# A change to a kernel

A Trainium2 kernel in Tile for eight cores. Each change is traced through the code before it is run; then its result is given, and at the end why.

## The inputs

From the reference program:

~~~python
kernel_name = 'mk_flamingo_gated_d1_seqx_r4_33f162'
~~~

The reference program's inputs, by name, type and shape, before any split over the cores:

~~~text
x: bfloat16 [4, 512, 512]
ctx_1024: bfloat16 [4, 512, 256]
g_xattn: bfloat16 [1]
g_ffn: bfloat16 [1]
L0_xattn_in_proj_w: bfloat16 [512, 256]
L0_xattn_conv_w: bfloat16 [512, 4]
L0_xattn_conv_b: bfloat16 [512]
L0_xattn_x_proj_w: bfloat16 [48, 512]
L0_xattn_dt_proj_w: bfloat16 [512, 16]
L0_xattn_dt_proj_b: bfloat16 [512]
L0_xattn_A_log: bfloat16 [512, 16]
L0_xattn_D: bfloat16 [512]
L0_ffn_w1: bfloat16 [2048, 512]
L0_ffn_g1: bfloat16 [512]
L0_ffn_w2: bfloat16 [2048, 512]
L0_ffn_g2: bfloat16 [512]
L0_ffn_w3: bfloat16 [512, 2048]
L0_ffn_g3: bfloat16 [2048]
~~~

## The kernel

This version passes the check below.

~~~python
import concourse.bass as bass
import concourse.tile as tile
from concourse import mybir
from concourse.kernels.custom_comms.operand import DstId, remote_transfer
from concourse.replica_groups import crosses_d2d, dma_engine_bitmask_d2d
from concourse.libnrt import PhysicalAddress, logical_to_physical_core_id
F32 = mybir.dt.float32
BF16 = mybir.dt.bfloat16
F16 = mybir.dt.float16
ALU = mybir.AluOpType
ACT = mybir.ActivationFunctionType
AX = mybir.AxisListType
ROUND16 = 1536.0
ATANH_HALF = 0.5493061443340549
BATCH = ("core_a", "core_b")
ALL = ("core_a", "core_b", "hbm")
def input_shard_spec():
    return {
        "x": (BATCH, None, None),
        "ctx_1024": (BATCH, None, None),
        "L0_xattn_dt_proj_w": ("hbm", None),
        "L0_xattn_dt_proj_b": ("hbm",),
        "L0_xattn_A_log": ("hbm", None),
        "L0_xattn_D": ("hbm",),
        "L0_ffn_w1": (ALL, None),
        "L0_ffn_w2": (ALL, None),
        "L0_ffn_w3": (None, ALL),
    }
def _arms(tc):
    for arm in tc.SwitchCoreId([mybir.EngineType.Pool], n=256):
        rank = arm.logical % 8
        base = arm.logical - rank
        def phys_of(r, base=base, arm=arm):
            return PhysicalAddress.from_phys(logical_to_physical_core_id(base + r, arm.node_id_4, trn_type="TRN2"))
        yield arm, rank, phys_of
def kernel(tc, ins, outs):
    nc = tc.nc
    with (
        tc.sbuf_pool(name="const", bufs=1) as cp,
        tc.sbuf_pool(name="work", bufs=2) as wp,
        tc.tile_pool(name="dram", bufs=1, space=bass.MemoryType.DRAM) as dp,
        tc.psum_pool(name="ps", bufs=2) as pp,
    ):
        wall = cp.tile([128, 8, 2048], BF16, name="wall")
        wdown = cp.tile([128, 8, 1024], BF16, name="wdown")
        srecv = cp.tile([1, 8, 4], F32, name="srecv")
        xr = [cp.tile([128, 2, 256], F32, name=f"xr{t}") for t in range(2)]
        og = [cp.tile([128, 8, n], BF16, name=f"og{t}") for t, n in enumerate((512, 256, 256))]
        with tc.collective(
            replica_groups=[list(range(8))],
            shared_outs=[wall[:], wdown[:], srecv[:], xr[0][:], xr[1][:], og[0][:], og[1][:], og[2][:]],
            sems=8,
        ) as cc:
            _body(tc, nc, ins, outs, cp, wp, dp, pp, cc, wall, wdown, srecv, xr, og)
def _body(tc, nc, ins, outs, cp, wp, dp, pp, cc, wall, wdown, srecv, xr, og):
    qcm = tc.sbuf_pool(name="pro", bufs=1)
    qp = qcm.__enter__()
    V, S, G, T, Y = nc.vector, nc.scalar, nc.gpsimd, nc.tensor, nc.sync
    ident = cp.tile([128, 128], BF16, name="ident")
    V.memset(ident[:], 0.0)
    G.affine_select(out=ident[:], in_=ident[:], compare_op=ALU.not_equal, fill=1.0, base=0, pattern=[[-1, 128]], channel_multiplier=1)
    ctx = qp.tile([128, 4, 256], BF16, name="ctx")
    win = qp.tile([128, 4, 256], BF16, name="win")
    cw = qp.tile([128, 4, 4], BF16, name="cw")
    alog = qp.tile([128, 2, 16], BF16, name="alog")
    xw = qp.tile([48, 512], BF16, name="xw")
    cb = qp.tile([128, 4], BF16, name="cb")
    dtw = qp.tile([128, 2, 16], BF16, name="dtw")
    dtb = qp.tile([128, 2], BF16, name="dtb")
    xz = qp.tile([128, 2, 512], BF16, name="xz")
    gsc = qp.tile([128, 2], BF16, name="gsc")
    dsk = qp.tile([128, 2], BF16, name="dsk")
    wf = [qp.tile([128, 2, 512] if i < 2 else [128, 4, 256], BF16, name=f"wf{i}") for i in range(3)]
    with tc.manual_schedule(engines={mybir.EngineType.SP, mybir.EngineType.Activation, mybir.EngineType.Pool}):
        Y.dma_start(out=ctx[:], in_=ins["ctx_1024"][0].rearrange("(t p) d -> p t d", p=128))
        S.dma_start(out=win[:], in_=ins["L0_xattn_in_proj_w"].rearrange("(t p) d -> p t d", p=128))
        G.dma_start(out=alog[:], in_=ins["L0_xattn_A_log"].rearrange("(t p) n -> p t n", p=128))
        Y.dma_start(out=cb[:], in_=ins["L0_xattn_conv_b"].rearrange("(t p) -> p t", p=128), allow_slow_non_contiguous=True)
        G.dma_start(out=cw[:], in_=ins["L0_xattn_conv_w"].rearrange("(t p) k -> p t k", p=128))
        S.dma_start(out=xw[:], in_=ins["L0_xattn_x_proj_w"][:, :])
        Y.dma_start(out=wf[0][:], in_=ins["L0_ffn_w1"].rearrange("(t p) d -> p t d", p=128))
        Y.dma_start(out=wf[1][:], in_=ins["L0_ffn_w2"].rearrange("(t p) d -> p t d", p=128))
        S.dma_start(out=dtw[:], in_=ins["L0_xattn_dt_proj_w"].rearrange("(t p) r -> p t r", p=128))
        Y.dma_start(out=dtb[:], in_=ins["L0_xattn_dt_proj_b"].rearrange("(t p) -> p t", p=128), allow_slow_non_contiguous=True)
        Y.dma_start(out=wf[2][:], in_=ins["L0_ffn_w3"].rearrange("(t p) d -> p t d", p=128))
        G.dma_start(out=gsc[:, 0:1], in_=ins["g_xattn"][:].partition_broadcast(128))
        G.dma_start(out=gsc[:, 1:2], in_=ins["g_ffn"][:].partition_broadcast(128))
    pid = Y.partition_id()
    h = Y.snap(pid & 1)
    hv = V.snap(V.partition_id() & 1)
    Y.dma_start(out=xz[:], in_=ins["x"][0, bass.ds(h * 256, 256), :].rearrange("(t p) d -> p t d", p=128))
    Y.dma_start(out=dsk[:], in_=ins["L0_xattn_D"].rearrange("(t p) -> p t", p=128), allow_slow_non_contiguous=True)
    zer = qp.tile([128, 512], BF16, name="zer")
    V.memset(zer[:], 0.0)
    xin = qp.tile([128, 4, 515], BF16, name="xin")
    V.memset(xin[:, :, 0:3], 0.0)
    onec = cp.tile([128, 1], F32, name="onec")
    V.memset(onec[:], 1.0)
    oner = cp.tile([1, 128], F32, name="oner")
    V.memset(oner[:], 1.0)
    big = cp.tile([128, 2], BF16, name="big")
    V.memset(big[:], 30000.0)
    mhalf = cp.tile([128, 2], F32, name="mhalf")
    V.memset(mhalf[:], -0.5)
    r16 = cp.tile([128, 1], F32, name="r16")
    V.memset(r16[:], -ROUND16)
    zcol = cp.tile([128, 1], F32, name="zcol")
    V.memset(zcol[:], 0.0)
    zsil = cp.tile([128, 1], F32, name="zsil")
    p16 = cp.tile([128, 1], F32, name="p16")
    V.memset(p16[:], ROUND16)
    wsum = qp.tile([128, 4], F32, name="wsum")
    V.memset(wsum[:], 0.0)
    halves = (slice(0, 256), slice(256, 512))
    am = cp.tile([128, 2, 16], F32, name="am")
    ctxT = qp.tile([128, 2, 512], BF16, name="ctxT")
    winT = qp.tile([128, 2, 512], BF16, name="winT")
    dcw = qp.tile([128, 4, 4, 128], BF16, name="dcw")
    cbf = cp.tile([128, 4], F32, name="cbf")
    dtbf = cp.tile([128, 2], F32, name="dtbf")
    dskf = cp.tile([128, 2], F32, name="dskf")
    dD = cp.tile([128, 2, 128], BF16, name="dD")
    u = qp.tile([128, 4, 512], BF16, name="u")
    uo = cp.tile([128, 2, 512], BF16, name="uo")
    tg = cp.tile([128, 2], F32, name="tg")
    zs = cp.tile([128, 2, 512], F32, name="zs")
    xwT = qp.tile([128, 4, 48], BF16, name="xwT")
    dtwT = qp.tile([16, 2, 128], BF16, name="dtwT")
    xd = cp.tile([48, 512], BF16, name="xd")
    cdram = dp.tile([16, 512], BF16, name="cdram")
    cbc = cp.tile([128, 16, 512], BF16, name="cbc")
    delta = cp.tile([128, 2, 512], BF16, name="delta")
    du = qp.tile([128, 2, 512], BF16, name="du")
    bT = cp.tile([128, 4, 48], BF16, name="bT")
    duT = cp.tile([128, 4, 256], BF16, name="duT")
    dB = cp.tile([128, 4, 16, 128], BF16, name="dB")
    dA_diag = cp.tile([128, 2, 16, 128], BF16, name="dA_diag")
    d0 = cp.tile([128, 2, 16], F32, name="d0")
    junk = qp.tile([128, 1024], BF16, name="junk")
    zst = [[wp.tile([128, n], F32, name=f"z{nm}{i}", bufs=1) for nm, n in (("s", 6), ("m", 2), ("v", 1), ("r", 1), ("b", 1))] for i in range(2)]
    wsl = qp.tile([1, 4], F32, name="wsl")
    stot = qp.tile([1, 4], F32, name="stot")
    hident = cp.tile([128, 128], BF16, name="hident")
    identh = cp.tile([128, 128], F16, name="identh")
    identf = cp.tile([128, 128], F32, name="identf")
    V.tensor_scalar(hident[:], ident[:], 0.5, None, op0=ALU.mult)
    V.tensor_copy(identh[:], ident[:])
    V.tensor_copy(identf[:], ident[:])
    wps = pp.tile([128, 512], F32, name="ps_warm", tag="y", bufs=1)
    def warm(n):
        for _ in range(n):
            T.matmul(wps[:], lhsT=zer[:, 0:128], rhs=zer[:], start=True, stop=True)
    def diag(out, vec, w):
        G.affine_select(
            out=out, in_=vec.unsqueeze(2).to_broadcast([128, w, 128]),
            compare_op=ALU.is_equal, fill=0.0, base=0, pattern=[[0, w], [-1, 128]], channel_multiplier=1,
        )
    def diagb(hf, parts):
        for ns in parts:
            for t in (2 * hf, 2 * hf + 1):
                diag(dB[:, t, ns, :], bT[:, t, 16 + ns.start : 16 + ns.stop], ns.stop - ns.start)
    def zstats(i):
        st, mv, ve, rs, nb = zst[i]
        V.bn_stats(st[:], xz[:, i, :])
        V.bn_aggr(mv[:], st[:])
        V.tensor_scalar(ve[:], mv[:, 1:2], 1e-5, None, op0=ALU.add)
        G.tensor_tensor(rs[:], ve[:], mhalf[:, 0:1], op=ALU.pow)
    def znb(i):
        st, mv, ve, rs, nb = zst[i]
        V.tensor_scalar(nb[:], mv[:, 0:1], rs[:], -1.0, op0=ALU.mult, op1=ALU.mult)
    def zgate(i):
        st, mv, ve, rs, nb = zst[i]
        S.activation(zs[:, i, :], xz[:, i, :], ACT.Silu, bias=nb[:], scale=rs[:])
    E = mybir.EngineType
    with tc.manual_schedule(engines={E.PE, E.DVE, E.Activation, E.Pool}):
        S.activation(am[:], alog[:], ACT.Exp)
        S.activation(tg[:, 0:1], onec[:], ACT.Silu)
        S.activation(tg[:], gsc[:], ACT.Tanh)
        warm(7)
        for t in range(4):
            diag(dcw[:, t, :, :], cw[:, t, :], 4)
        cps = [pp.tile([128, 512], BF16, name="ps_cT", tag="xp") for k in range(2)]
        for k in range(2):
            for t in range(4):
                T.transpose(cps[k][:, t * 128 : t * 128 + 128], ctx[:, t, k * 128 : k * 128 + 128], ident[:])
            V.tensor_copy(ctxT[:, k, :], cps[k][:])
        nps = [pp.tile([128, 512], BF16, name="ps_wT", tag="ad") for k in range(2)]
        for k in range(2):
            for t in range(4):
                T.transpose(nps[k][:, t * 128 : t * 128 + 128], win[:, t, k * 128 : k * 128 + 128], ident[:])
            V.tensor_copy(winT[:, k, :], nps[k][:])
        for i in range(2):
            S.activation(junk[:], wf[i][:].rearrange("p a b -> p (a b)"), ACT.Abs, accum_out=wsum[:, i : i + 1])
        V.tensor_copy(cbf[:], cb[:])
        xwps = pp.tile([128, 4, 48], BF16, name="ps_xwT", tag="tr", bufs=1)
        for t in range(4):
            T.transpose(xwps[:, t, :], xw[:, t * 128 : t * 128 + 128], ident[0:48, 0:48])
        dtps = pp.tile([16, 2, 128], BF16, name="ps_dtT", tag="up", bufs=2)
        for t in range(2):
            T.transpose(dtps[:, t, :], dtw[:, t, :], ident[:])
        warm(2)
        def in_proj(t):
            ps = pp.tile([128, 512], F32, name="ps_in", tag="xp")
            for k in range(2):
                T.matmul(ps[:], lhsT=winT[:, k, t * 128 : t * 128 + 128], rhs=ctxT[:, k, :], start=(k == 0), stop=(k == 1))
            V.tensor_copy(xin[:, t, 3:515], ps[:])
        def conv(t):
            ps2 = pp.tile([128, 512], F32, name="ps_cv", tag="ad")
            for k in range(4):
                T.matmul(ps2[:], lhsT=dcw[:, t, k, :], rhs=xin[:, t, k : k + 512], start=(k == 0), stop=(k == 3))
            S.activation(u[:, t, :], ps2[:], ACT.Silu, bias=cbf[:, t : t + 1])
        in_proj(0)
        in_proj(1)
        V.tensor_copy(xwT[:], xwps[:])
        in_proj(2)
        conv(0)
        zstats(0)
        in_proj(3)
        zstats(1)
        conv(1)
        znb(0)
        znb(1)
        zgate(0)
        diag(dA_diag[:, 0, :, :], am[:, 0, :], 16)
        V.tensor_reduce(wsum[:, 2:3], wf[2][:].rearrange("p a b -> p (a b)"), axis=AX.X, op=ALU.add, apply_absolute_value=True)
        conv(2)
        wps1 = pp.tile([128, 4], F32, name="ps_ws", tag="up", bufs=2)
        T.matmul(wps1[0:1, :], lhsT=onec[:], rhs=wsum[:], start=True, stop=True)
        V.tensor_copy(wsl[:], wps1[0:1, :])
        inc = cc.remote_dma_broadcast_einops(srecv[:], wsl[:], remote_sem=cc.sems[0], repeat="R p c -> S p R c")
        cc.wait_inc(cc.sems[0], inc, acquire=[srecv[:]], expected_ns=5000)
        zgate(1)
        conv(3)
        diag(dA_diag[:, 1, :, :], am[:, 1, :], 16)
        for t in (1, 2):
            G.memset(og[t][:], 0.0)
        V.memset(og[0][:, 4:8, :], 0.0)
        V.tensor_copy(dtwT[:], dtps[:])
        V.tensor_copy(dtbf[:], dtb[:])
        V.memset(og[0][:, 0:4, :], 0.0)
        xps = pp.tile([48, 512], F32, name="ps_xd", tag="up", bufs=2)
        for t in range(4):
            T.matmul(xps[:], lhsT=xwT[:, t, :], rhs=u[:, t, :], start=(t == 0), stop=(t == 3))
        for hf in range(2):
            V.tensor_copy(xd[:, halves[hf]], xps[:, halves[hf]])
            Y.dma_start(out=cdram[:, halves[hf]], in_=xd[32:48, halves[hf]])
        V.tensor_copy(uo[:], u[:, bass.ds(hv * 2, 2), :])
        for ns, hf in ((slice(0, 4), 0), (slice(4, 16), 0), (slice(0, 16), 1)):
            Y.dma_start(out=cbc[:, ns, halves[hf]], in_=cdram[ns, halves[hf]].partition_broadcast(128))
        bpss = []
        for hf in range(2):
            for t in range(2):
                ps = pp.tile([128, 256], F32, name="ps_dt", tag=("xp", "up")[hf], bufs=2)
                T.matmul(ps[:], lhsT=dtwT[:, t, :], rhs=xd[0:16, halves[hf]], start=True, stop=True)
                S.activation(delta[:, t, halves[hf]], ps[:], ACT.Softplus, bias=dtbf[:, t : t + 1])
            if hf == 0:
                bps = pp.tile([128, 4, 48], BF16, name="ps_bT", tag="tr", bufs=1)
                for t in range(4):
                    T.transpose(bps[:, t, :], xd[:, t * 128 : t * 128 + 128], ident[0:48, 0:48])
                V.tensor_copy(bT[:], bps[:])
                diagb(0, (slice(0, 2), slice(2, 4), slice(4, 8)))
        V.tensor_reduce(stot[:], srecv[:].rearrange("p r c -> p c r"), axis=AX.X, op=ALU.add)
    def du_transpose(hf):
        for t in range(2):
            V.tensor_tensor(du[:, t, halves[hf]], delta[:, t, halves[hf]], uo[:, t, halves[hf]], op=ALU.mult)
        dps = pp.tile([128, 2, 256], BF16, name="ps_duT", tag=("xp", "up")[hf], bufs=2)
        for e in range(2):
            for t in range(2):
                T.transpose(dps[:, t, e * 128 : e * 128 + 128], du[:, e, (2 * hf + t) * 128 : (2 * hf + t) * 128 + 128], ident[:])
        return dps
    def du_out(hf, dps):
        V.tensor_copy(duT[:, 2 * hf : 2 * hf + 2, :], dps[:])
    sm = cp.tile([128, 4], F32, name="sm")
    thr = cp.tile([128, 4], F32, name="thr")
    nthr = cp.tile([128, 4], F32, name="nthr")
    wt = cp.tile([128, 3072], BF16, name="wt")
    def thresholds():
        V.tensor_scalar(sm[:], sps[:], 1.0 / (2048 * 512), None, op0=ALU.mult)
        V.tensor_scalar(thr[:], sm[:], 1e-8, ATANH_HALF, op0=ALU.add, op1=ALU.mult)
        V.tensor_scalar(nthr[:], thr[:], -1.0, None, op0=ALU.mult)
    def decay0():
        for t in range(2):
            V.tensor_tensor(d0[:, t, :], am[:, t, :], delta[:, t, 256:257].to_broadcast([128, 16]), op=ALU.mult)
    def diag_d():
        V.tensor_copy(dskf[:], dsk[:])
        for t in range(2):
            V.tensor_scalar(dD[:, t, :], ident[:], dskf[:, t : t + 1], None, op0=ALU.mult)
    masks = {}
    def sign(i, neg):
        m = qp.tile([128, 1024], BF16, name=f"mask{neg}", bufs=2)
        S.activation(m[:], wf[i][:].rearrange("p a b -> p (a b)"), ACT.Sign, bias=(thr if neg else nthr)[:, i : i + 1])
        masks[i, neg] = m[:].rearrange("p (a b) -> p a b", a=2 if i < 2 else 4)
    def ternary(i, bk):
        ps = pp.tile([128, 512], F32, name="ps_w", tag="up", bufs=2)
        for q in range(4):
            kt, ot = (2 * bk + q // 2, q % 2) if i < 2 else (bk, q)
            sl = slice(q * 128, q * 128 + 128)
            for neg in range(2):
                T.matmul(ps[:, sl], lhsT=masks[i, neg][:, ot, kt * 128 : kt * 128 + 128], rhs=hident[:], start=(q == 0 and neg == 0), stop=(q == 3 and neg == 1), skip_group_check=True)
        S.copy(wt[:, i * 1024 + bk * 512 : i * 1024 + bk * 512 + 512], ps[:])
    def send_weights():
        inc = cc.remote_dma_broadcast_einops(wall[:], wt[:, 0:2048], remote_sem=cc.sems[1], repeat="R p c -> S p R c")
        cc.wait_inc(cc.sems[1], inc, acquire=[wall[:]], expected_ns=14000)
    def send_down_weights():
        inc = cc.remote_dma_broadcast_einops(wdown[:], wt[:, 2048:3072], remote_sem=cc.sems[6], repeat="R p c -> S p R c")
        cc.wait_inc(cc.sems[6], inc, acquire=[wdown[:]], expected_ns=8000)
    xres = cp.tile([128, 2, 512], BF16, name="xres")
    g12 = cp.tile([128, 2, 512], BF16, name="g12")
    g3 = cp.tile([128, 2048], BF16, name="g3")
    def late_loads():
        Y.dma_start(
            out=xres[:],
            in_=ins["x"][0].rearrange("(t q p) d -> p q t d", t=2, q=2)[:, bass.ds(h, 1), :, :].rearrange("p q t d -> p (q t) d"),
        )
        Y.dma_start(out=g12[:, 0, :], in_=ins["L0_ffn_g1"][:].partition_broadcast(128))
        Y.dma_start(out=g12[:, 1, :], in_=ins["L0_ffn_g2"][:].partition_broadcast(128))
        Y.dma_start(out=g3[:], in_=ins["L0_ffn_g3"][:].partition_broadcast(128))
    asc = cp.tile([128, 4], F32, name="asc")
    a3g = cp.tile([128, 1], F32, name="a3g")
    lp = cp.tile([128, 2, 4], F32, name="lp")
    def atanh_s():
        S.activation(lp[:, 0, :], sm[:], ACT.Ln, bias=1.0, scale=1.0)
        S.activation(lp[:, 1, :], sm[:], ACT.Ln, bias=1.0, scale=-1.0)
    def atanh_scale():
        V.tensor_tensor(asc[:], lp[:, 0, :], lp[:, 1, :], op=ALU.subtract)
        V.tensor_scalar(asc[:], asc[:], 0.5 / 127.0, None, op0=ALU.mult)
        V.tensor_tensor(a3g[:], asc[:, 2:3], tg[:, 1:2], op=ALU.mult)
    carry = cp.tile([128, 2, 16], BF16, name="carry")
    yT = [cp.tile([128, 2, 256], F32, name=f"yT{t}") for t in range(2)]
    on_dve = {2, 6, 10, 14, 18, 22, 23, 31}
    ads, xps_, das, hss, prs, yps_ = {}, {}, {}, {}, {}, {}
    def place(p):
        return p // 16, (p // 8) % 2, p % 8, slice(2 * (p % 8), 2 * (p % 8) + 2)
    def mm_xp(p):
        hf, et, j, n2 = place(p)
        xp = xps_[p] = pp.tile([128, 2, 256], F32, name="xp", tag="xp")
        for q in range(2):
            T.matmul(xp[:, :, q * 128 : q * 128 + 128], lhsT=duT[:, 2 * hf + q, et * 128 : et * 128 + 128], rhs=dB[:, 2 * hf + q, n2, :], start=(q == 0), stop=(q == 1 and hf == 0), skip_group_check=True)
        if hf == 1:
            T.matmul(xp[:, :, 0:1], lhsT=ident[:], rhs=carry[:, et, n2].unsqueeze(2), start=False, stop=True, skip_group_check=True)
    def mm_ad(p):
        hf, et, j, n2 = place(p)
        ad = pp.tile([128, 2, 256], F32, name="ad", tag="ad")
        for q in range(2):
            T.matmul(ad[:, q, :], lhsT=dA_diag[:, et, 2 * j + q, :], rhs=delta[:, et, halves[hf]], start=(q == 0), stop=False, skip_group_check=True)
        T.matmul(ad[:, :, 0:1], lhsT=ident[:], rhs=big[:].unsqueeze(2), start=False, stop=True, skip_group_check=True)
        da = das[p] = wp.tile([128, 512], F32, name="da", bufs=5)
        S.activation(da[:], ad[:].rearrange("p a b -> p (a b)"), ACT.Exp, scale=-1.0)
    def scan(p):
        hf, et, j, n2 = place(p)
        hs = wp.tile([128, 2, 256], BF16, name="hs", bufs=5)
        V.tensor_tensor_scan(hs[:].rearrange("p a b -> p (a b)"), das[p][:], xps_[p][:].rearrange("p a b -> p (a b)"), 0.0, ALU.mult, ALU.add)
        hss[p] = hs
        if p not in on_dve:
            product(p, G)
    def product(p, eng):
        hf, et, j, n2 = place(p)
        prs[p] = wp.tile([128, 2, 256], BF16, name="pr", bufs=5)
        eng.tensor_tensor(prs[p][:], hss[p][:], cbc[:, n2, halves[hf]], op=ALU.mult)
    def after_scan(p):
        hf, et, j, n2 = place(p)
        if p in on_dve:
            product(p, V)
        if hf == 0:
            V.tensor_tensor(carry[:, et, n2], d0[:, et, n2], hss[p][:, :, 255], op=ALU.mult)
    def mm_y(p):
        hf, et, j, n2 = place(p)
        if j == 0:
            yps_[p // 8] = pp.tile([128, 512], F32, name="yps", tag="y", bufs=1)
            T.matmul(yps_[p // 8][:, 0:256], lhsT=dD[:, et, :], rhs=uo[:, et, halves[hf]], start=True, stop=False)
        for q in range(2):
            T.matmul(yps_[p // 8][:, 0:256], lhsT=ident[:], rhs=prs[p][:, q, :], start=False, stop=(j == 7 and q == 1))
    ygs = {}
    def y_gate(g):
        hf, et, j, n2 = place(8 * g)
        ygs[g] = wp.tile([128, 256], F32, name="yg")
        V.tensor_tensor(ygs[g][:], yps_[g][:, 0:256], zs[:, et, halves[hf]], op=ALU.mult)
    def y_transpose(g):
        hf, et, j, n2 = place(8 * g)
        for q in range(2):
            T.transpose(yps_[g][:, 256 + q * 128 : 384 + q * 128], ygs[g][:, q * 128 : q * 128 + 128], identf[:])
        S.copy(yT[hf][:, :, et * 128 : et * 128 + 128], yps_[g][:, 256:512].rearrange("p (a b) -> p a b", a=2))
    def exchange(hf):
        for arm, rank, phys_of in _arms(tc):
            par = rank & 1
            sends = []
            for dst, lt, mask in ((rank, par, 0x00FF), (rank ^ 1, 1 - par, 0xFF00)):
                to = phys_of(dst)
                sends.append(
                    remote_transfer(
                        dst_ids=[DstId(rid=to.rid, pnc=to.pnc)], dma_engine_mask=mask,
                        remote_sem=cc.sems[2 + hf].sem, src=yT[hf][:, lt, :], dst=xr[hf][:, par, :],
                    )
                )
            cc.remote_dma_fused(sends)
        cc.wait_inc(cc.sems[2 + hf], 16, acquire=[xr[hf][:]], expected_ns=3500)
    def step(s, hooks=()):
        if s + 1 < 32:
            mm_xp(s + 1)
        if s + 3 < 32:
            mm_ad(s + 3)
        if s < 32:
            scan(s)
        if 0 < s <= 32:
            after_scan(s - 1)
        for p in range(32):
            if max(p + 3, 13 + 8 * (p // 8 - 1) if p >= 8 else 0) == s:
                mm_y(p)
        if s >= 10 and (s - 10) % 8 == 0 and s < 34:
            y_gate((s - 10) // 8)
        if s >= 12 and (s - 12) % 8 == 0 and s < 36:
            y_transpose((s - 12) // 8)
        for f, *a in hooks:
            f(*a)
    def rounded(eng, out, src, scale):
        if eng is S:
            S.activation(out[:], src, ACT.Identity, bias=p16[:], scale=scale)
        else:
            V.tensor_scalar(out[:], src, scale, ROUND16, op0=ALU.mult, op1=ALU.add)
    def unrounded(eng, out, ps):
        if eng is S:
            S.activation(out, ps, ACT.Identity, bias=r16[:])
        else:
            V.tensor_scalar(out, ps, -ROUND16, None, op0=ALU.add)
    keep = {}
    def keep_warm(n):
        if not keep:
            keep[0] = pp.tile([128, 512], F32, name="ps_keep", tag="tr", bufs=1)
        for _ in range(n):
            T.matmul(keep[0][:], lhsT=ident[:], rhs=uo[:, 0, :], start=True, stop=True)
    class Ffn:
        def __init__(self, t):
            self.t = t
        def rs(self):
            G.tensor_tensor(self.tt[:], self.ve[:], mhalf[:, 0:1], op=ALU.pow)
        def stats(self):
            t = self.t
            x1 = self.x1 = fp.tile([128, 512], F32, name="x1")
            V.scalar_tensor_tensor(x1[:], xr[t][:].rearrange("p a b -> p (a b)"), tg[:, 0:1], xres[:, t, :], op0=ALU.mult, op1=ALU.add)
        def stats2(self, now=True):
            t = self.t
            st = fp.tile([128, 6], F32, name="fst")
            V.bn_stats(st[:], self.x1[:])
            mv = self.mv = fp.tile([128, 2], F32, name="fmv")
            V.bn_aggr(mv[:], st[:])
            ve = self.ve = fp.tile([128, 1], F32, name="fve")
            V.tensor_scalar(ve[:], mv[:, 1:2], 1.0 + 1e-8, 1e-13, op0=ALU.mult, op1=ALU.add)
            self.tt = fp.tile([128, 1], F32, name="ftt")
            if now:
                self.rs()
            self.xg = fp.tile([128, 2, 512], F32, name="xg", bufs=1)
            self.am2, self.c2, self.r2, self.q2, self.dq = (fp.tile([128, 2], F32, name=n) for n in ("am2", "c2", "r2", "q2", "dq"))
            self.qT = fp.tile([128, 2, 4, 128], BF16, name="qT")
            self.hg = fp.tile([128, 4, 512], F32, name="hg")
            self.ss = fp.tile([128, 4], F32, name="ss")
            self.mx = fp.tile([128, 4], F32, name="mx")
            self.p, self.sl = {}, {}
        def gain(self, i, eng=V):
            eng.scalar_tensor_tensor(self.xg[:, i, :], self.x1[:], self.mv[:, 0:1], g12[:, i, :], op0=ALU.subtract, op1=ALU.mult)
        def absmax(self, i):
            V.tensor_reduce(self.am2[:, i : i + 1], self.xg[:, i, :], axis=AX.X, op=ALU.max, apply_absolute_value=True)
        def quant(self, k1):
            V.tensor_scalar(self.c2[:, k1], self.am2[:, k1], self.tt[:], 1e-4, op0=ALU.mult, op1=ALU.max)
            V.reciprocal(self.r2[:, k1], self.c2[:, k1])
            V.tensor_scalar(self.q2[:, k1], self.r2[:, k1], self.tt[:], 127.0, op0=ALU.mult, op1=ALU.mult)
        def ints(self, i, eng=V):
            qb = fp.tile([128, 512], F16, name="qb3", bufs=4)
            rounded(eng, qb, self.xg[:, i, :], self.q2[:, i : i + 1])
            ps = self.qps = pp.tile([128, 4, 128], F16, name="ps_qT", tag="ad")
            for k in range(4):
                T.transpose(ps[:, k, :], qb[:, k * 128 : k * 128 + 128], identh[:])
        def ints_out(self, i, eng=V):
            unrounded(eng, self.qT[:, i, :, :], self.qps[:])
            V.tensor_tensor(self.dq[:, i : i + 1], self.c2[:, i : i + 1], asc[:, i : i + 1], op=ALU.mult)
        def up_mm(self, c, i):
            p = pp.tile([128, 512], F32, name=f"p{i}", tag=("up", "xp")[i], bufs=2)
            self.p[c, i] = p
            for k in range(4):
                T.matmul(
                    p[:], lhsT=self.qT[:, i, k, :],
                    rhs=wall[:, 2 * c : 2 * c + 2, i * 1024 + k * 256 : i * 1024 + k * 256 + 256],
                    start=(k == 0), stop=(k == 3),
                )
            if i == 0:
                self.sl[c] = fp.tile([128, 512], F32, name="sl")
                S.activation(self.sl[c][:], p[:], ACT.Silu, scale=self.dq[:, 0:1], bias=zsil[:])
        def up_post(self, c, eng=G):
            hh = fp.tile([128, 512], F32, name="hh")
            V.scalar_tensor_tensor(hh[:], self.p[c, 1][:], self.dq[:, 1:2], self.sl[c][:], op0=ALU.mult, op1=ALU.mult)
            S.activation(self.sl[c][:], hh[:], ACT.Square, accum_out=self.ss[:, c : c + 1])
            eng.tensor_tensor(self.hg[:, c, :], hh[:], g3[:, c * 512 : c * 512 + 512], op=ALU.mult)
        def up_max(self, c):
            V.tensor_reduce(self.mx[:, c : c + 1], self.hg[:, c, :], axis=AX.X, op=ALU.max, apply_absolute_value=True)
        def mid(self):
            sq = fp.tile([128, 1], F32, name="sq")
            V.tensor_reduce(sq[:], self.ss[:], axis=AX.X, op=ALU.add)
            V.tensor_scalar(sq[:], sq[:], 1.0 / 2048, 1e-8, op0=ALU.mult, op1=ALU.add)
            rr = fp.tile([128, 1], F32, name="rr")
            G.tensor_tensor(rr[:], sq[:], mhalf[:, 0:1], op=ALU.pow)
            self.rr = rr
        def mid_max(self):
            self.m3 = fp.tile([128, 1], F32, name="m3")
            V.tensor_reduce(self.m3[:], self.mx[:], axis=AX.X, op=ALU.max)
        def mid2(self):
            c3 = self.c3 = fp.tile([128, 1], F32, name="c3")
            V.tensor_scalar(c3[:], self.m3[:], self.rr[:], 1e-4, op0=ALU.mult, op1=ALU.max)
            r3 = fp.tile([128, 1], F32, name="r3")
            V.reciprocal(r3[:], c3[:])
            self.q3 = fp.tile([128, 1], F32, name="q3")
            V.tensor_scalar(self.q3[:], r3[:], self.rr[:], 127.0, op0=ALU.mult, op1=ALU.mult)
            if self.t == 0:
                po = pp.tile([128, 512], F32, name="po", tag="y", bufs=1)
                self.po = {0: po[:], 256: po[:, 256:512]}
            else:
                self.po = {n: pp.tile([128, 512], F32, name=f"po{n}", tag=g, bufs=b)[:] for n, g, b in ((0, "tr", 1), (256, "up", 2))}
            self.qb3, self.dps = {}, {}
        def down_q(self, c, eng=V):
            self.qb3[c] = fp.tile([128, 512], F16, name="qb3", bufs=4)
            rounded(eng, self.qb3[c], self.hg[:, c, :], self.q3[:])
        def down_t(self, c, eng):
            ps = pp.tile([128, 4, 128], F16, name="ps_q3T", tag="ad")
            for k in range(4):
                T.transpose(ps[:, k, :], self.qb3[c][:, k * 128 : k * 128 + 128], identh[:])
            q3T = wp.tile([128, 2, 256], BF16, name="pr", bufs=5)
            self.dps[c] = q3T[:].rearrange("p a (b c) -> p (a b) c", c=128)
            unrounded(eng, self.dps[c], ps[:])
        def down_mm(self, c, sl=slice(0, 512)):
            for k in range(4):
                kk = 4 * c + k
                lo = (kk % 2) * 512
                T.matmul(
                    self.po[sl.start][:, 0 : sl.stop - sl.start], lhsT=self.dps[c][:, k, :], rhs=wdown[:, kk // 2, lo + sl.start : lo + sl.stop],
                    start=(kk == 0), stop=(kk == 15),
                )
        def fin0(self):
            self.dq3 = fp.tile([128, 1], F32, name="dq3")
            V.tensor_tensor(self.dq3[:], self.c3[:], a3g[:], op=ALU.mult)
        def fin(self, sl=slice(0, 512)):
            ob = wp.tile([128, 2, 256], BF16, name="hs", bufs=5)[:].rearrange("p a b -> p (a b)")[:, 0 : sl.stop - sl.start]
            V.scalar_tensor_tensor(ob, self.po[sl.start][:, 0 : sl.stop - sl.start], self.dq3[:], self.x1[:, sl], op0=ALU.mult, op1=ALU.add)
            return ob
    def gather():
        for arm, rank, phys_of in _arms(tc):
            dst = phys_of(0)
            d2d = dma_engine_bitmask_d2d()
            mask = d2d if crosses_d2d(arm.pa.pnc, dst.pnc) else 0xFFFF ^ d2d
            for o, ob in zip(order, obs):
                cc.remote_dma(
                    og[o][:, rank, :], ob, remote_sem=cc.sems[sem_of[o]],
                    pid=dst.pnc, routing_id=dst.rid, dma_engine_mask=mask,
                )
            if rank == 0:
                for o in order:
                    cc.wait_inc(cc.sems[sem_of[o]], 64, acquire=[og[o][:]], expected_ns=4000)
        ov = outs[0].rearrange("b (t h p) e -> t h p b e", t=2, h=2)
        for o in order:
            t, cols = ((0, slice(0, 512)), (1, slice(0, 256)), (1, slice(256, 512)))[o]
            iv = og[o][:].rearrange("p (b h) e -> h p b e", h=2)
            Y.dma_start(out=ov[t, 0][:, :, cols], in_=iv[0])
            (Y if t == 0 else S).dma_start(out=ov[t, 1][:, :, cols], in_=iv[1])
    order, sem_of = (0, 1, 2), (4, 5, 7)
    f0, f1 = Ffn(0), Ffn(1)
    two = lambda k: (slice(2 * k, 2 * k + 2),)
    hooks = {
        0: ((du_out, 1), (sign, 0, 1)),
        1: ((diagb, 0, (slice(8, 12),)), (late_loads,)),
        2: ((sign, 1, 0), (diagb, 0, (slice(12, 16),))),
        3: ((ternary, 0, 0),),
        4: ((sign, 1, 1), (diagb, 1, two(0))),
        5: ((ternary, 0, 1),),
        6: ((sign, 2, 0), (diagb, 1, two(1))),
        7: ((ternary, 1, 0),),
        8: ((sign, 2, 1), (diagb, 1, two(2))),
        9: ((ternary, 1, 1), (send_weights,)),
        10: ((ternary, 2, 0), (diagb, 1, two(3))),
        11: ((ternary, 2, 1),),
        12: ((diagb, 1, two(4)),),
        14: ((atanh_s,), (diagb, 1, two(5))),
        16: ((diagb, 1, two(6)),),
        18: ((diagb, 1, two(7)),),
        20: ((atanh_scale,),),
        21: ((exchange, 0),),
    }
    with tc.manual_schedule(engines={E.PE, E.DVE, E.Activation, E.Pool}):
        sps = pp.tile([128, 4], F32, name="ps_s", tag="tr", bufs=1)
        dps0 = du_transpose(0)
        T.matmul(sps[:], lhsT=oner[:], rhs=stot[:], start=True, stop=True)
        du_out(0, dps0)
        mm_ad(0)
        mm_xp(0)
        thresholds()
        dps1 = du_transpose(1)
        decay0()
        S.activation(d0[:], d0[:], ACT.Exp, scale=-1.0)
        mm_ad(1)
        mm_ad(2)
        sign(0, 0)
        hooks[0] = ((du_out, 1, dps1),) + hooks[0][1:] + ((diag_d,),)
        for s in range(22):
            step(s, hooks.get(s, ()))
    qcm.__exit__(None, None, None)
    fcm = tc.sbuf_pool(name="ffn", bufs=2, reuse_waits="tile")
    fp = fcm.__enter__()
    hooks = {30: ((S.activation, zsil[:], zcol[:], ACT.Silu),), 32: ((f0.stats,),)}
    with tc.manual_schedule(engines={E.PE, E.DVE, E.Activation, E.Pool}):
        for s in range(22, 35):
            step(s, hooks.get(s, ()))
        keep_warm(3)
        y_gate(3)
        y_transpose(3)
        f0.stats2(False)
        keep_warm(13)
        exchange(1)
        f0.rs()
        send_down_weights()
        f0.gain(0)
        f0.absmax(0)
        f0.quant(slice(0, 1))
        f0.ints(0)
        keep_warm(4)
        f0.ints_out(0, S)
        f0.gain(1)
        f0.absmax(1)
        f0.up_mm(0, 0)
        f0.quant(slice(1, 2))
        f0.ints(1)
        f0.ints_out(1, S)
        f0.up_mm(1, 0)
        f1.stats()
        f1.stats2()
        f0.up_mm(0, 1)
        f1.gain(0)
        f1.absmax(0)
        f0.up_mm(1, 1)
        f0.up_post(0)
        f1.quant(slice(0, 1))
        f0.up_mm(2, 0)
        f0.up_post(1)
        f0.up_mm(2, 1)
        f1.ints(0)
        f1.ints_out(0, S)
        f1.gain(1)
        f0.up_mm(3, 0)
        f1.absmax(1)
        f0.up_post(2)
        f0.up_mm(3, 1)
        f1.quant(slice(1, 2))
        f1.ints(1)
        f1.ints_out(1, S)
        f0.up_max(0)
        f1.up_mm(0, 0)
        f0.up_post(3)
        f0.up_max(1)
        f1.up_mm(0, 1)
        f0.up_max(2)
        f1.up_mm(1, 0)
        f1.up_post(0)
        f0.mid()
        f0.up_max(3)
        f0.mid_max()
        f1.up_mm(1, 1)
        f1.up_mm(2, 0)
        f0.mid2()
        f1.up_post(1)
        f0.down_q(0, V)
        f1.up_mm(2, 1)
        f1.up_max(0)
        f0.down_q(1, S)
        f0.down_t(0, S)
        f1.up_mm(3, 0)
        f1.up_post(2)
        f0.down_t(1, S)
        f0.down_q(2, V)
        f1.up_mm(3, 1)
        f1.up_max(1)
        f1.up_max(2)
        f0.down_mm(0)
        f1.up_post(3, V)
        f0.down_q(3, V)
        f0.down_t(2, S)
        f1.mid()
        f1.up_max(3)
        f1.mid_max()
        f0.down_mm(1)
        f0.down_t(3, S)
        f1.mid2()
        f1.down_q(0, V)
        f0.fin0()
        f1.down_q(1, S)
        f0.down_mm(2)
        f0.down_mm(3)
        f1.down_t(0, S)
        obs = [f0.fin()]
        f1.down_t(1, V)
        f1.down_q(2, V)
        f1.down_q(3, S)
        f1.fin0()
        A, B = slice(0, 256), slice(256, 512)
        f1.down_mm(0, A)
        f1.down_mm(0, B)
        f1.down_t(2, V)
        f1.down_mm(1, A)
        f1.down_t(3, S)
        f1.down_mm(1, B)
        f1.down_mm(2, A)
        f1.down_mm(3, A)
        obs.append(f1.fin(A))
        f1.down_mm(2, B)
        f1.down_mm(3, B)
        obs.append(f1.fin(B))
        gather()
    fcm.__exit__(None, None, None)
~~~

## The check

Each version is built for the chip and then run in the instruction-level simulator with its race detector on. The run must end, and the outputs must be finite and agree with the reference within bounds. A version can fail by a data race, a semaphore race, a deadlock, NaN or inf, wrong values, a read of memory that it has not written, or a refusal by the build. The simulator fills memory that was never written with NaN and refuses most reads of bytes that still belong to an earlier tile. Tile gives a tile its slot at its first write; tiles of one tag take their slots in the order in which the code first writes them, while other ready work may be reordered; a deadlock over slots is found when the kernel is built.

## Change 1, to the kernel above

~~~diff
--- before.py
+++ after.py
@@ -111,6 +111,7 @@
     V.memset(p16[:], ROUND16)
     wsum = qp.tile([128, 4], F32, name="wsum")
     V.memset(wsum[:], 0.0)
+    V.memset(og[0][:], 0.0)
     halves = (slice(0, 256), slice(256, 512))
     am = cp.tile([128, 2, 16], F32, name="am")
     ctxT = qp.tile([128, 2, 512], BF16, name="ctxT")
@@ -179,6 +180,7 @@
         warm(7)
         for t in range(4):
             diag(dcw[:, t, :, :], cw[:, t, :], 4)
+        G.memset(og[1][:], 0.0)
         cps = [pp.tile([128, 512], BF16, name="ps_cT", tag="xp") for k in range(2)]
         for k in range(2):
             for t in range(4):
@@ -223,24 +225,21 @@
         zgate(0)
         diag(dA_diag[:, 0, :, :], am[:, 0, :], 16)
         V.tensor_reduce(wsum[:, 2:3], wf[2][:].rearrange("p a b -> p (a b)"), axis=AX.X, op=ALU.add, apply_absolute_value=True)
+        V.memset(og[2][:], 0.0)
         conv(2)
-        wps1 = pp.tile([128, 4], F32, name="ps_ws", tag="up", bufs=2)
+        zgate(1)
+        conv(3)
+        diag(dA_diag[:, 1, :, :], am[:, 1, :], 16)
+        V.tensor_copy(dtwT[:], dtps[:])
+        V.tensor_copy(dtbf[:], dtb[:])
+        xps = pp.tile([48, 512], F32, name="ps_xd", tag="up", bufs=2)
+        for t in range(4):
+            T.matmul(xps[:], lhsT=xwT[:, t, :], rhs=u[:, t, :], start=(t == 0), stop=(t == 3))
+        wps1 = pp.tile([128, 4], F32, name="ps_ws", tag="tr", bufs=1)
         T.matmul(wps1[0:1, :], lhsT=onec[:], rhs=wsum[:], start=True, stop=True)
         V.tensor_copy(wsl[:], wps1[0:1, :])
         inc = cc.remote_dma_broadcast_einops(srecv[:], wsl[:], remote_sem=cc.sems[0], repeat="R p c -> S p R c")
         cc.wait_inc(cc.sems[0], inc, acquire=[srecv[:]], expected_ns=5000)
-        zgate(1)
-        conv(3)
-        diag(dA_diag[:, 1, :, :], am[:, 1, :], 16)
-        for t in (1, 2):
-            G.memset(og[t][:], 0.0)
-        V.memset(og[0][:, 4:8, :], 0.0)
-        V.tensor_copy(dtwT[:], dtps[:])
-        V.tensor_copy(dtbf[:], dtb[:])
-        V.memset(og[0][:, 0:4, :], 0.0)
-        xps = pp.tile([48, 512], F32, name="ps_xd", tag="up", bufs=2)
-        for t in range(4):
-            T.matmul(xps[:], lhsT=xwT[:, t, :], rhs=u[:, t, :], start=(t == 0), stop=(t == 3))
         for hf in range(2):
             V.tensor_copy(xd[:, halves[hf]], xps[:, halves[hf]])
             Y.dma_start(out=cdram[:, halves[hf]], in_=xd[32:48, halves[hf]])
~~~

### Trace

1. Hunks in order.
 - Before the first compute block: adds `V.memset(og[0][:], 0.0)`, covering [128, 8, 512] BF16.
 - After the `dcw` diagonals: adds `G.memset(og[1][:], 0.0)`, [128, 8, 256].
 - After the `wsum[:, 2:3]` reduction: adds `V.memset(og[2][:], 0.0)`, moved from Pool to Vector.
 - `zgate(1)`, `conv(3)`, the second `dA_diag`, `dtwT`, `dtbf` and the `xps` matmuls now precede the sum matmul.
 - `wps1` moves from tag "up" (2 slots) to "tr" (1 slot). The broadcast on `cc.sems[0]` and its wait follow it. The four old memsets go.

2. Coverage of og. The old `og[0]` was zeroed as 0:4 and 4:8, and the new memset takes all 8. `og[1]` and `og[2]` are zeroed whole, as the loop over (1, 2) did. The tiles are named `og0` to `og2` in `kernel` and passed in, so the names exist before use. SBUF memset is legal on both engines. No byte loses its initial value.

3. Can a peer's gather land before a local memset? A peer writes `og` only in `gather()`, after its up and down matmuls have used `wall` and `wdown`, which need this core's broadcasts on sems[1] and sems[6]. This core's `wt` comes from `masks`, made with `thr`, which Vector writes in `thresholds()`, and `thr` derives from `stot`. The Vector memset of `og[2]` precedes the `wsl` copy in the manually ordered block. The Pool memset of `og[1]` precedes every Pool send.

4. The `og[0]` memset sits outside the manual block; could it float late? It has no inputs, and the Vector memsets around it are in the same position. Even if it were placed later, Tile tracks the local write against the later acquire of `og[0]`. Nothing in the text lets it drift past the whole ordered stream to the weight sends. The move is earlier, not later, than in the old version, so the distance to the remote write grows.

5. PSUM space: y 1 + xp 2 + ad 2 + tr 1 + up 2 = 8 banks, one per slot. `ps_ws` is 16 bytes per partition and `xwps` is 4*48*2 = 384, so both fit one bank. The total stays at 8.

6. Slot chain for "tr": `xwps`, then `ps_ws`, then `bps`, then `ps_s`, then `ps_keep`. `xwps` is read by `V.tensor_copy(xwT[:], xwps[:])`, issued between `in_proj(1)` and `in_proj(2)`, well before the new matmul. `ps_ws` is read by `V.tensor_copy(wsl[:], wps1[0:1, :])`. `bps` is first written by transposes after the hf = 0 `ps_dt` matmuls, later on PE. Each release precedes the next writer and needs nothing from it.

7. Slot chain for "up": `dtps` slot 0, `xps` slot 1, hf = 1 `ps_dt` t=0 slot 0, t=1 slot 1, then `dps1`, then the `ps_w` tiles. The t=0 tile needs `V.tensor_copy(dtwT[:], dtps[:])`, issued earlier. The t=1 tile needs both `xd` copies of `xps`, which Vector also issues before. Removing `wps1` shifts parity only; with two slots every wait points backward.

8. Does in-order issue make a cycle across engines? PE runs conv(2), conv(3), the four `xps` matmuls, then the sum matmul.
 - `xps` needs all of `u`: Activation does conv(2), `zgate(1)`, conv(3). `zgate(1)` needs `nb` from `znb(1)`, earlier on Vector.
 - Vector, before the `wsl` copy, does `dtwT` (from PE transposes long done) and `dtbf` (a load).
 - The sum matmul needs `wsum`: zeroed, columns 0 and 1 by the Abs activations, column 2 by the reduction, all earlier. Column 3 stays zero.
 - Pool does the second `dA_diag` from `am`, then the send. No edge returns to a later instruction.

9. The sum matmul writes row 0, columns 0:4, with `start=True`, and the copy reads exactly those. The Trainium skill's PSUM page says a first matmul clears bits over its whole bank, and here the bank holds no open group: the `xwps` transposes have been read and `xps` lives in another bank. Values are untouched.

10. Semaphore and consumer. `cc.sems[0]` still has one broadcast and one wait with the same `inc`. All eight cores send before waiting, so a Pool wait cannot close a ring between cores. The reader `V.tensor_reduce(stot[:], srecv...)` still follows the wait, and `acquire=[srecv[:]]` covers it. No barrier was lost: the work that left its place after the wait reads only local tiles.

11. New neighbours. The `og[1]` memset sits between `dcw` diagonals and the `zstats` power ops, all on disjoint tiles. The `og[2]` memset follows a reduction on other bytes. Any shared-port contention costs time only.

12. Weighing: nothing found breaks. The riskiest new access is `wps1` in the single "tr" slot, closed by the earlier `xwT` copy and the `wsl` copy before `bps`. Next is `og[0]` outside the ordered block. The forecast is a pass.

Verdict before the run: it passes the check (chance of passing: 90 in 100).

### Result

The version passed the check.

## Why change 1 passed

A near version failed with a data race:

~~~text
concourse.bass_interp.WorkerRaceCondition: Worker process crashed during simulation: 1 (exit code 1)
Worker 1 raised bass_rust.RaceCondition: Multi-core race on og0_110: prior op issued by core 0, current op issued by core 4 (detected on core 0)
WRITE(og0_110) without proper synchronization with prior op WRITE(og0_110) which is core 0 Pool instruction #71, but this WRITE is only synchronized with core 0 Pool instructions through #69.
Prior Instruction I-1627 :  PL Memset out=[dt.bfloat16@og0_110_set+2048:[[4096, 128], [1, 2048]]] mode=Const constant=0  update:S[Pool_88]++1 layer=timed_kernel
[cut]
~~~

From that version to this one:

~~~diff
--- before.py
+++ after.py
@@ -112,4 +112,5 @@
     wsum = qp.tile([128, 4], F32, name="wsum")
     V.memset(wsum[:], 0.0)
+    V.memset(og[0][:], 0.0)
     halves = (slice(0, 256), slice(256, 512))
     am = cp.tile([128, 2, 16], F32, name="am")
@@ -180,5 +181,5 @@
         for t in range(4):
             diag(dcw[:, t, :, :], cw[:, t, :], 4)
-        G.memset(og[0][:, 0:4, :], 0.0)
+        G.memset(og[1][:], 0.0)
         cps = [pp.tile([128, 512], BF16, name="ps_cT", tag="xp") for k in range(2)]
         for k in range(2):
@@ -225,4 +226,5 @@
         diag(dA_diag[:, 0, :, :], am[:, 0, :], 16)
         V.tensor_reduce(wsum[:, 2:3], wf[2][:].rearrange("p a b -> p (a b)"), axis=AX.X, op=ALU.add, apply_absolute_value=True)
+        V.memset(og[2][:], 0.0)
         conv(2)
         zgate(1)
@@ -610,7 +612,4 @@
         exchange(1)
         f0.rs()
-        G.memset(og[0][:, 4:8, :], 0.0)
-        for t in (1, 2):
-            G.memset(og[t][:], 0.0)
         send_down_weights()
         f0.gain(0)
~~~

The risk is a peer's gather write landing on core 0's zeroing of `og`. `acquire=[og[o][:]]` orders only core 0's own later accesses. A peer must learn that the memset completed, here through data that core 0 sends it.

The near version's #71 memset matches `G.memset(og[0][:, 4:8, :], 0.0)`: offset 2048 is 4 × 512. It was issued after `f0.rs()` and before `send_down_weights()`. Core 4 needs that send before its gather, yet is synchronized only through Pool #69. So a send issued later on the same queue did not vouch for the memset. The message sets this rule; the GPSIMD page agrees that completion gates only what waits on an instruction's semaphore.

Here each memset lies before something a send waits for. `V.memset(og[0][:], 0.0)` and `V.memset(og[2][:], 0.0)` are written ahead of `V.tensor_copy(wsl[:], wps1[0:1, :])`, on the same engine, and the broadcast reads `wsl`. `G.memset(og[1][:], 0.0)` precedes the Pool `pow` of `zstats`; `znb` on Vector reads `rs` before the `wsl` copy. In the starting kernel the Pool memsets preceded `diagb`, whose `dB` feeds PE work ahead of the `wt` copies.

On a chip. No chip run of this version is shown, and a pass in the simulator leaves that open.

The trace in hindsight. The forecast was right. Step 3 decided it, and its Vector half is sound. Its Pool half, "precedes every Pool send", gives issue order only; the near version's memset also preceded `send_down_weights()` and raced. The order comes from `rs`, `znb` and the `wsl` copy.

Step 4 is false in leaning on "the later acquire of `og[0]`": an acquire does not order a peer's write. Its claim that the memset cannot drift was a guess about scheduling; the pass settles it for the simulator.

Step 10 is right that no ring closes, but false in supposing "a Pool wait" for this count: `cc.wait_inc` executes nothing by default, so it is no Pool wait. The banks (1 + 2 + 2 + 1 + 2 = 8), the 384 bytes and both slot chains recount correctly as far as they go; step 6 leaves out `po0`, which follows `ps_keep` on "tr", and step 7 leaves out the later `p0` and `po256` tiles on "up".

To carry over. When the zeroing of a remotely written buffer moves, find a later value that depends on that engine's progress past the memset and that a send to the writers waits for. Being earlier on the Pool queue than a send is not enough.
